# A change to a kernel

A Trainium2 kernel in raw Bass. Each change is traced through the code before it is run; then its result is given, and at the end why.

## The inputs

From the reference program:

~~~python
kernel_name = 'mk_metaformer_d1_conv_nhwc128_r2_3d5edc'
_drawn_inputs = setup_inputs
def setup_inputs(seed: int=0):
    np.random.seed(seed)
    _w = jnp.asarray
    def _rec_inputs():
        import jax
        import jax.numpy as jnp
        _gk = jax.random.key(seed)
        x = -0.0003972 + 0.9999 * jax.random.normal(jax.random.fold_in(_gk, 1), (1, 160, 160, 64), jnp.float32)
        return x
    x = _rec_inputs()
    def _L0_conv_setup():
        import jax, jax.numpy as jnp
        import numpy as np
        B, N, D, H, DH = (1, 160, 64, 4, 32)
        INNER = H * DH
        key = jax.random.key(seed)
        ks = jax.random.split(key, 7)
        sd = D ** (-0.5)
        return {'pairwise_repr': jax.random.normal(ks[0], (B, N, N, D), dtype=jnp.float32), 'mask': jnp.ones((B, N), dtype=bool), 'Wq': jax.random.normal(ks[1], (D, INNER), dtype=jnp.float32) * sd, 'Wk': jax.random.normal(ks[2], (D, INNER), dtype=jnp.float32) * sd, 'Wv': jax.random.normal(ks[3], (D, INNER), dtype=jnp.float32) * sd, 'Wg': jax.random.normal(ks[4], (D, INNER), dtype=jnp.float32) * sd, 'Wo': jax.random.normal(ks[5], (INNER, D), dtype=jnp.float32) * INNER ** (-0.5), 'Wb': jax.random.normal(ks[6], (D, H), dtype=jnp.float32) * sd}
    _L0_conv_all = _L0_conv_setup()
    _L0_conv_in = {k: v for k, v in _L0_conv_all.items() if k in ('mask', 'Wq', 'Wk', 'Wv', 'Wg', 'Wo', 'Wb')}
    del _L0_conv_all
    def _L0_ffn_setup():
        import jax, jax.numpy as jnp
        import numpy as np
        B, N, D, C, E, K = (8, 4096, 64, 64, 8, 2)
        key = jax.random.key(seed)
        k0, k1, k2 = jax.random.split(key, 3)
        x = jax.random.normal(k0, (B, N, D), dtype=jnp.float32)
        router_w = jax.random.normal(k1, (D, E), dtype=jnp.float32) * 0.05
        router_b = jnp.zeros((E,), dtype=jnp.float32)
        expert_w = jax.random.normal(k2, (E, D, C), dtype=jnp.float32) * (1.0 / np.sqrt(D))
        expert_b = jnp.zeros((E, C), dtype=jnp.float32)
        return {'x': x, 'router_w': router_w, 'router_b': router_b, 'expert_w': expert_w, 'expert_b': expert_b}
    _L0_ffn_all = _L0_ffn_setup()
    _L0_ffn_in = {k: v for k, v in _L0_ffn_all.items() if k in ('router_w', 'router_b', 'expert_w', 'expert_b')}
    del _L0_ffn_all
    return {'x': x, 'L0_conv_mask': _L0_conv_in['mask'], 'L0_conv_Wq': _L0_conv_in['Wq'], 'L0_conv_Wk': _L0_conv_in['Wk'], 'L0_conv_Wv': _L0_conv_in['Wv'], 'L0_conv_Wg': _L0_conv_in['Wg'], 'L0_conv_Wo': _L0_conv_in['Wo'], 'L0_conv_Wb': _L0_conv_in['Wb'], 'L0_ffn_router_w': _L0_ffn_in['router_w'], 'L0_ffn_router_b': _L0_ffn_in['router_b'], 'L0_ffn_expert_w': _L0_ffn_in['expert_w'], 'L0_ffn_expert_b': _L0_ffn_in['expert_b']}
def setup_inputs(seed=0):
    import zlib
    import numpy as np
    out = dict(_drawn_inputs(seed))
    spreads = {'L0_ffn_router_b': (0.0, 0.1), 'L0_ffn_expert_b': (0.0, 0.1)}
    factors = {}
    for name, (base, spread) in spreads.items():
        noise = np.random.default_rng([zlib.crc32(name.encode()), seed]).standard_normal(out[name].shape)
        drawn = base * np.exp(spread * noise) if base else spread * noise
        out[name] = jnp.asarray(drawn.astype(out[name].dtype))
    for name, factor in factors.items():
        out[name] = (out[name] * factor).astype(out[name].dtype)
    return out
~~~

## The kernel

This version passes the check below. Parts that the changes do not touch are left out, as marked.

~~~python
from contextlib import ExitStack
import concourse.bass as bass
from concourse import mybir
ALU = mybir.AluOpType
ACT = mybir.ActivationFunctionType
AX = mybir.AxisListType
F32 = mybir.dt.float32
F16 = mybir.dt.float16
P = 128
N = 160
D = 64
H = 4
DH = 32
E = 8
RG = 4
TG = RG * N
T = TG // P
GROUPS = N // RG
PAIRS = GROUPS // 2
# ... lines 20 to 23 left out
UP = 16.0
SCALE = DH ** -0.5
# ... lines 26 to 28 left out
def need(eng, sem, value):
    if isinstance(value, int) and value <= 0:
        return
    eng.wait_ge(sem, value)
def build(nc, x, WqT, WkT, Wv, Wg, Wo, Wb, router_w, router_b, expert_w, expert_b, mask, out):
    with ExitStack() as ctx:
        def sb(name, shape, dt=F32):
            return ctx.enter_context(nc.sbuf_tensor(name, shape, dt))
        def sem(name):
            return ctx.enter_context(nc.semaphore(name))
        ps_scores = [[ctx.enter_context(nc.psum_tensor(f"ps_scores{a}{b}", [P, 512], F32))
# ... lines 40 to 53 left out
        w_raw = sb("w_raw", [P, 844])
        w_hi = sb("w_hi", [P, 844], F16)
        w_lo = sb("w_lo", [P, 844], F16)
        qk_raw = sb("qk_raw", [P, 2, P])
        g_hi = sb("g_hi", [P, H, P], F16)
        g_lo = sb("g_lo", [P, H, P], F16)
        rb = sb("rb", [P, T, E])
        eb_raw = sb("eb_raw", [P, T, D])
        eb_hi = sb("eb_hi", [P, T, D], F16)
        eb_diff = sb("eb_diff", [P, T, D])
        eb_sel = sb("eb_sel", [P, T, D], F16)
        is_lo = sb("is_lo", [P, 2])
# ... lines 66 to 68 left out
        V0, G0, X0, R0, B0, O0 = 0, 128, 256, 768, 776, 780
# ... lines 70 to 79 left out
        mask_u8 = sb("mask_u8", [P, N], mybir.dt.uint8)
        pen = sb("pen", [P, N])
        xs_mask = [sb(f"xs_mask{a}", [P, TG], F16) for a in range(2)]
# ... lines 83 to 116 left out
        wb_loaded, w_loaded, const_ready = sem("wb_loaded"), sem("w_loaded"), sem("const_ready")
        wprep, wb_ready, gprod_done, w_ready = sem("wprep"), sem("wb_ready"), sem("gprod_done"), sem("w_ready")
# ... lines 119 to 131 left out
        g_done, g_evac = sem("g_done"), sem("g_evac")
        av_done, og_done, ogh_done, ogl_done = sem("av_done"), sem("og_done"), sem("ogh_done"), sem("ogl_done")
        wo_done, x1_done = sem("wo_done"), sem("x1_done")
# ... lines 135 to 138 left out
        e_done, prod_done, mix_step, cb_done, yall_done, res_done = (
            sem("e_done"), sem("prod_done"), sem("mix_step"), sem("cb_done"), sem("yall_done"), sem("res_done"))
# ... lines 141 to 146 left out
        def pairs_loop(eng, body, first, end):
            with eng.Fori(0, (end - first) // 2) as i:
                body(i * 2 + first, first % 2)
                body(i * 2 + (first + 1), 1 - first % 2)
# ... lines 151 to 168 left out
        N_WLOAD = 2 * 4 + 3 + T + 3 * T + 1
        @KE.sync
        def _(sp):
            def at(g, size):
                return g * size if isinstance(g, int) else sp.snap(g * size)
            def load_x(m, a):
                start = at(m, 2 * TG * D)
                need(sp, lnA, 3 * m - 3)
                sp.dma_start(xin[a][:], x_flat[bass.ds(start, 2 * TG * D)].rearrange("(p t d) -> p t d", p=P, t=T2)).then_inc(x_loaded[a], 16)
            def keep_xs(m, a):
                start = at(m, 2 * TG)
                sp.wait_ge(xs_made, m + 1)
                sp.dma_start(xs_all[:, bass.ds(start, 2 * TG)], xs_pair[a][:]).then_inc(xs_kept[a], 16)
            def store_bias(m, a):
                start = at(m, 2 * P * N)
                sp.wait_ge(b_evac, m + 1)
                sp.dma_start(b_flat[bass.ds(start, 2 * P * N)].rearrange("(k p j) -> p k j", k=2, p=P), b_stage[a][:]).then_inc(b_written[a], 16)
            for m in range(2):
                load_x(m, m)
            for half_ in range(2):
                sp.dma_start(w_raw[64 * half_:64 * half_ + 64, B0:B0 + 4], Wb).then_inc(wb_loaded, 16)
            ld = lambda dst, src: sp.dma_start(dst, src).then_inc(w_loaded, 16)
            for half_ in range(2):
                rows = slice(64 * half_, 64 * half_ + 64)
                ld(w_raw[rows, V0:V0 + 128], Wv)
                ld(w_raw[rows, G0:G0 + 128], Wg)
                ld(w_raw[rows, X0:X0 + 512].rearrange("p (e c) -> p e c", e=E), expert_w.rearrange("e d c -> d e c"))
                ld(w_raw[rows, R0:R0 + 8], router_w)
                load_x(2 + half_, half_)
            ld(w_raw[:, O0:O0 + 64], Wo)
            ld(qk_raw[:, 0, :], WqT)
            ld(qk_raw[:, 1, :], WkT)
            ld(mask_u8[D:P, :], mask.broadcast_to([P - D, N]))
            load_x(4, 0)
            keep_xs(0, 0)
            for t in range(T):
                ld(rb[:, t, :], router_b.rearrange("(a e) -> a e", a=1).broadcast_to([P, E]))
            load_x(5, 1)
            keep_xs(1, 1)
            store_bias(0, 0)
            sp.wait_ge(const_ready, 1)
            def load_eb(part):
# ... lines 211 to 223 stand in the diff
                store_bias(n - 4, n % 2)
                if n == PAIRS + 1:
                    for a in range(2):
                        sp.wait_ge(b_written[a], 16 * (P // (2 * RG) // 2))
                    sp.dma_start(bias32[:, 0:H, :], b_dram[0:P, 0:H, :]).then_inc(b_loaded[0], 16)
            def load_xs(g, a):
                start = at(g, TG)
                need(sp, s_done, 8 * (g - 1))
                sp.dma_start(xs[a][:], xs_all[:, bass.ds(start, TG)]).then_inc(xs_loaded[a], 16)
                sp.dma_start(xs_mask[a][0:D, :], xs_all[0:D, bass.ds(start, TG)]).then_inc(xs_loaded[a], 16)
            load_xs(0, 0)
            load_xs(1, 1)
            for a in range(2):
                sp.wait_ge(b_written[a], 16 * (PAIRS // 2))
            for h in range(H):
                sp.dma_start(bias32[32 * h:32 * h + 32, H, :], b_dram[P:N, h, :]).then_inc(b_loaded[1], 16)
            def load_res(g, a):
                start = at(g, TG * D)
                need(sp, x1_done, g - 1)
                sp.dma_start(xin[a][:, 0:T], tokens(x_flat, start)).then_inc(x_loaded[a], 16)
            def store(g, a):
                start = at(g, TG * D)
                sp.wait_ge(res_done, g + 1)
                sp.dma_start(tokens(out_flat, start), res[a][:]).then_inc(res_stored[a], 16)
            for a in range(2):
                sp.wait_ge(xs_kept[a], 16 * (PAIRS // 2))
# ... lines 250 to 258 left out
            pairs_loop(sp, phase2, 4, GROUPS)
            for g in range(GROUPS - 4, GROUPS):
                store(g, g % 2)
            for a in range(2):
                sp.wait_ge(res_stored[a], 16 * (GROUPS // 2))
        @KE.gpsimd
        def _(pool):
            pool.memset(eb_raw[:], 0.0).then_inc(const_ready, 1)
# ... lines 267 to 272 left out
            pool.memset(is_lo[:], 0.0).then_inc(const_ready, 1)
# ... lines 274 to 280 left out
            pool.affine_select(out=is_lo[:, 1:2], in_=is_lo[:, 1:2], compare_op=ALU.is_ge, fill=1.0, base=-80,
                               pattern=[[0, 1]], channel_multiplier=1).then_inc(const_ready, 1)
            def ln_scale(g, a, w, sums, step, eps, own):
                pool.wait_ge(sums, g + 1)
                pool.tensor_tensor(ln_v[a][:, 0:w], ln_s[a][:, 2, 0:w], eps[:, 0:w], ALU.add).then_inc(own, 1)
# ... lines 286 to 289 left out
                pool.tensor_tensor(xn[a][:, 0:w], xc[a][:, 0:w], ln_s[a][:, 3, 0:w].unsqueeze(2).broadcast_to([P, w, D]),
                                   ALU.mult).then_inc(own, 1)
            def phase1(n, a, do):
                if do[1]: ln_scale(n - 1, 1 - a, T2, lnS, lo_ready, eps1, lnP)
            run_phase1(pool, phase1)
            def norm_main(g, r):
# ... lines 296 to 298 left out
                pool.tensor_tensor(pn_main[a][:], probs[a][:, 0:H, 0:P],
                                   rinv[a][:, 0:H].unsqueeze(2).broadcast_to([P, H, P]), ALU.mult).then_inc(pnm_done, 1)
            def og_low(g, r):
                pool.wait_ge(ogh_done, 4 * g + r + 1)
                pool.tensor_tensor(og_lo[:, N * r:N * r + N], og[:, N * r:N * r + N], og_hi[:, N * r:N * r + N],
                                   ALU.subtract).then_inc(ogl_done, 1)
            def mix(g, t):
                a, b = t % 2, 15 * g + 3 * t
                pool.wait_ge(prod_done, 5 * g + t + 1)
                pool.tensor_tensor(add1[a][:], prod[a][:, 0:4, :], prod[a][:, 4:8, :], ALU.add).then_inc(mix_step, 1)
                pool.wait_ge(mix_step, b + 1)
                pool.tensor_tensor(add2[a][:], add1[a][:, 0:2, :], add1[a][:, 2:4, :], ALU.add).then_inc(mix_step, 1)
                pool.wait_ge(mix_step, b + 2)
                if t == 0:
                    need(pool, yall_done, g)
                pool.tensor_tensor(ymix[:, t, :], add2[a][:, 0, :], add2[a][:, 1, :], ALU.add).then_inc(mix_step, 1)
            def step(n, a, do):
                att, wo, ex, fin, _ = do
                for r in range(RG):
                    if wo: og_low(n - 1, r)
# ... lines 319 to 329 stand in the diff
            def square(g, a, w, src_done, sums, own):
                act.wait_ge(src_done, 3 * g + 3)
                need(act, sums, g - 1)
                act.activation(sq[a][:, 0:w], xc[a][:, 0:w], ACT.Square).then_inc(own, 1)
            def high(g, a, w, scaled, transposed, own):
                act.wait_ge(scaled, 3 * g + 3)
# ... lines 336 to 345 left out
            def phase1(n, a, do):
                if do[0]: square(n, a, T2, lnA, lnS, sq_done)
                if do[2]: make_xs(n - 2, a)
                if do[1]: high(n - 1, 1 - a, T2, lnP, t1_done, hi_ready)
            run_phase1(act, phase1)
            def exp(n, r, u):
# ... lines 352 to 355 left out
                for k in range(k0, k1):
                    e = act.activation(probs[a][:, k, :], ps_scores[a][u][:, (k - k0) * N:(k - k0 + 1) * N], ACT.Exp,
                                       bias=negmax[a][:, k:k + 1], accum_out=psum_row[a][:, k:k + 1])
                e.then_inc(exp_done, 1)
            def pt_alpha(n, r):
# ... lines 361 to 363 left out
                act.activation(pt_main[a][:, :, 0:P], ps_pt[:].rearrange("j (h i) -> j h i", h=H),
# ... lines 365 to 371 left out
            def y_high(g, c, h):
                act.wait_ge(y_done, 8 * g + 4 * c + h + 1)
                need(act, s_done, 8 * (g - 1) + 4 * (c + 1))
                act.activation(y_hi[c][:, h, :], ps_y[:, 0:CH], ACT.Copy, scale=1.0 / UP).then_inc(yhi_done, 1)
# ... lines 376 to 379 left out
            def keep_v(n, a):
                act.wait_ge(v_done, n + 1)
                need(act, av_done, 4 * (n - 1))
                act.activation(v_main[a][:], ps_m[:].rearrange("j (r e) -> j r e", r=RG), ACT.Copy,
                               scale=1.0 / UP).then_inc(v_evac, 1)
            def tanh_gate(n, a, c):
                act.wait_ge(g_done, 2 * n + c + 1)
                need(act, og_done, 4 * (n - 1))
                act.activation(gate[a][:, CH * c:CH * c + CH], ps_m[:, 0:CH], ACT.Tanh,
                               scale=0.5 / UP).then_inc(g_evac, 1)
# ... lines 390 to 393 left out
            def router_exp(g):
                act.wait_ge(rt_step, 21 * g + 12)
                act.activation(rs[:, 5, :], rs[:, 4, :], ACT.Exp, scale=1.0 / UP).then_inc(rt_exp, 1)
            def keep_coef(g):
                act.wait_ge(ct_done, g + 1)
                act.activation(c_t[:], ps_m16[:, 0:P], ACT.Copy).then_inc(ct_evac, 1)
            def step(n, a, do):
                att, wo, ex, fin, more = do
                for r in range(RG):
                    g1, r1, on1 = back(n, r, 1, do)
                    g2, r2, on2 = back(n, r, 2, do)
                    g3, r3, on3 = back(n, r, 3, do)
# ... lines 406 to 412 stand in the diff
                    if att: exp(n, r, 0)
                    if r == 2 and ex: keep_xs2(n - 2)
                    if on2: pt_alpha(g2, r2)
# ... lines 416 to 421 stand in the diff
                    if r == 1 and more: y_high(n + 1, 0, 0)
                    if r == 2 and more: y_high(n + 1, 0, 3)
                    if on3: og_high(g3, r3)
                    if r == 0 and att: tanh_gate(n, a, 1)
                    if r == 3 and ex: router_exp(n - 2)
            for h in range(H):
# ... lines 428 to 430 left out
        def _(dve):
            made = [0]
            def prep(ins):
                ins.then_inc(wprep, 1)
                made[0] += 1
                dve.wait_ge(wprep, made[0])
            for c in range(2):
                prep(dve.memset(y_lo[c][D:P, :, :], 32768.0))
            prep(dve.memset(wb[:], 0.0))
            dve.wait_ge(const_ready, N_CONST)
            for h in range(H):
                prep(dve.memset(headmask[32 * h:32 * h + 32, h:h + 1], 1.0 / UP))
            prep(dve.tensor_copy(ident16[:], ident[:]))
            dve.wait_ge(wb_loaded, 32)
            prep(dve.tensor_scalar(wb[:, 0, 0:H], w_raw[:, B0:B0 + H], UP, None, ALU.mult))
            prep(dve.scalar_tensor_tensor(out=wb[:, 1, 0:H], in0=w_raw[:, B0:B0 + H], scalar=UP, in1=wb[:, 0, 0:H],
                                          op0=ALU.mult, op1=ALU.subtract))
            dve.nop().then_inc(wb_ready, 1)
            def total(g, a, w, src, own):
                dve.tensor_reduce(ln_s[a][:, 0, 0:w], src[a][:, 0:w], AX.X, ALU.add).then_inc(own, 1)
            def mean(g, a, w, own):
                dve.wait_ge(own, 3 * g + 1)
                dve.tensor_scalar(ln_s[a][:, 1, 0:w], ln_s[a][:, 0, 0:w], -1.0 / D, None, ALU.mult).then_inc(own, 1)
            def center(g, a, w, src, own, used_by_square, used_by_scale):
# ... lines 455 to 457 left out
                dve.tensor_tensor(xc[a][:, 0:w], src[a][:, 0:w], ln_s[a][:, 1, 0:w].unsqueeze(2).broadcast_to([P, w, D]),
                                  ALU.add).then_inc(own, 1)
            def sum_squares(g, a, w, squared, scaled, own):
                dve.wait_ge(squared, g + 1)
                need(dve, scaled, 3 * (g - 1))
                dve.tensor_reduce(ln_s[a][:, 2, 0:w], sq[a][:, 0:w], AX.X, ALU.add).then_inc(own, 1)
            def low(g, a, w, high_done, own):
# ... lines 465 to 470 stand in the diff
                    total(n, a, T2, xin, lnA)
                if do[1]: sum_squares(n - 1, 1 - a, T2, sq_done, lnP, lnS)
                if do[0]: mean(n, a, T2, lnA)
                if do[2]: low(n - 2, a, T2, hi_ready, lo_ready)
                if do[0]: center(n, a, T2, xin, lnA, sq_done, lnP)
                if do[3]:
                    dve.wait_ge(b_done, n - 2)
# ... lines 478 to 506 stand in the diff
                prep(dve.tensor_tensor(bias_lo[:, part], bias32[:, part], bias_hi[:, part], ALU.subtract))
            dve.nop().then_inc(b_ready, 1)
            def row_max(n, r, u):
                a, k0, k1 = r % 2, (0, 3)[u], (3, NT)[u]
                i = 8 * n + 2 * r + u
                dve.wait_ge(s_done, i + 1)
                dve.tensor_reduce(negmax[a][:, k0:k1],
                                  ps_scores[a][u][:, 0:(k1 - k0) * N].rearrange("i (k j) -> i k j", j=N),
                                  AX.X, ALU.max, negate=True).then_inc(max_done, 1)
            def norm_rest(n, r):
# ... lines 517 to 523 left out
                dve.tensor_scalar(pn_pack[a][:], probs[a][:, H, :], rinv[a][:, H:NT], None, ALU.mult).then_inc(pnr_done, 1)
                dve.tensor_tensor(pn_rest[a][:], probs[a][:, 0:H, P:N],
                                  rinv[a][:, 0:H].unsqueeze(2).broadcast_to([P, H, REST]), ALU.mult).then_inc(pnr_done, 1)
# ... lines 527 to 531 left out
            def y_low(g, c, h):
                i = 8 * g + 4 * c + h
                dve.wait_ge(yhi_done, i + 1)
                dve.scalar_tensor_tensor(out=y_lo[c][0:D, h, :], in0=ps_y[0:D, 0:CH], scalar=1.0 / UP,
                                         in1=y_hi[c][0:D, h, :], op0=ALU.mult, op1=ALU.subtract).then_inc(ylo_done, 1)
            def gated(n, r, a):
                q = 4 * n + r
                dve.wait_ge(av_done, q + 1)
                dve.wait_ge(g_evac, 2 * n + 2)
                need(dve, ogl_done, q - 3)
                dve.scalar_tensor_tensor(out=og[:, N * r:N * r + N], in0=gate[a][:, N * r:N * r + N], scalar=1.0,
                                         in1=ps_o[:, 0:N], op0=ALU.add, op1=ALU.mult).then_inc(og_done, 1)
            def keep_v_rest(n, a):
                dve.wait_ge(vr_done, n + 1)
                need(dve, av_done, 4 * (n - 1))
                dve.tensor_tensor(v_bd[a][:],
                                  ps_m[:, 0:RG * DH].rearrange("j (r e) -> j r e", r=RG).unsqueeze(2).broadcast_to([P, RG, H, DH]),
                                  headmask[:].unsqueeze(1).unsqueeze(3).broadcast_to([P, RG, H, DH]),
                                  ALU.mult).then_inc(vr_evac, 1)
            def attention_out(g, a):
                dve.wait_ge(wo_done, g + 1)
                dve.wait_ge(x_loaded[a], 4 * GROUPS + 8 * g + 16 - 8 * a)
                need(dve, res_done, g - 1)
                dve.scalar_tensor_tensor(out=x1[a][:], in0=ps_m[:, 0:T * D].rearrange("p (t d) -> p t d", t=T),
                                         scalar=0.5 / UP, in1=xin[a][:, 0:T], op0=ALU.mult, op1=ALU.add).then_inc(x1_done, 1)
                dve.wait_ge(x1_done, g + 1)
                total(g, a, T, x1, ln2A)
                mean(g, a, T, ln2A)
                center(g, a, T, x1, ln2A, sq2_done, ln2P)
            wide = lambda v: v.unsqueeze(2).broadcast_to([P, T, E])
            def route(g, steps):
                L, tt, red = lg[:], dve.tensor_tensor, dve.tensor_reduce
                flat = coef[:].rearrange("p t e -> p (t e)")
                for k in steps:
                    if k == 0:
                        dve.wait_ge(rt_done, g + 1)
                        tt(L, ps_m[:, 0:T * E].rearrange("p (t e) -> p t e", t=T), rb[:], ALU.add).then_inc(lg_done, 1)
                        continue
                    if k == 1:
                        dve.wait_ge(lg_done, g + 1)
                    else:
                        dve.wait_ge(rt_step, 21 * g + k - 1)
                    if k == 13:
                        dve.wait_ge(rt_exp, g + 1)
                    if k == 1: i = red(rs[:, 0, :], L, AX.X, ALU.max)
                    if k == 2: i = tt(rt[:, 0], L, wide(rs[:, 0, :]), ALU.is_equal)
                    if k == 3: i = tt(rt[:, 1], rt[:, 0], order[:], ALU.mult)
                    if k == 4: i = red(rs[:, 1, :], rt[:, 1], AX.X, ALU.max)
                    if k == 5: i = tt(rt[:, 2], rt[:, 1], wide(rs[:, 1, :]), ALU.is_equal)
                    if k == 6: i = dve.scalar_tensor_tensor(out=rt[:, 3], in0=rt[:, 2], scalar=-FAR, in1=L,
                                                            op0=ALU.mult, op1=ALU.add)
                    if k == 7: i = red(rs[:, 2, :], rt[:, 3], AX.X, ALU.max)
                    if k == 8: i = tt(rt[:, 4], rt[:, 3], wide(rs[:, 2, :]), ALU.is_equal)
                    if k == 9: i = tt(rt[:, 5], rt[:, 4], order[:], ALU.mult)
                    if k == 10: i = red(rs[:, 3, :], rt[:, 5], AX.X, ALU.max)
                    if k == 11: i = tt(rt[:, 6], rt[:, 5], wide(rs[:, 3, :]), ALU.is_equal)
                    if k == 12: i = tt(rs[:, 4, :], rs[:, 2, :], rs[:, 0, :], ALU.subtract)
                    if k == 13: i = dve.tensor_scalar(rs[:, 6, :], rs[:, 5, :], 1.0, None, ALU.add)
                    if k == 14: i = dve.reciprocal(rs[:, 7, :], rs[:, 6, :])
                    if k == 15: i = tt(rs[:, 8, :], rs[:, 5, :], rs[:, 7, :], ALU.mult)
                    if k == 16: i = tt(rt[:, 7], rt[:, 2], wide(rs[:, 7, :]), ALU.mult)
                    if k == 17: i = tt(rt[:, 0], rt[:, 6], wide(rs[:, 8, :]), ALU.mult)
                    if k == 18: i = tt(coef[:], rt[:, 7], rt[:, 0], ALU.add)
                    if k == 19: i = dve.tensor_copy(c_stack[:, 0:40], flat)
                    if k == 20: i = tt(c_stack[:, 40:80], flat, c_stack[:, 0:40], ALU.subtract)
                    if k == 21: i = dve.tensor_copy(c_stack[:, 80:120], c_stack[:, 0:40])
                    i.then_inc(rt_step, 1)
            def weigh(g, t):
                a = t % 2
                dve.wait_ge(e_done, 5 * g + t + 1)
                if t == 0:
                    dve.wait_ge(rt_step, 21 * g + 18)
                if t >= 2:
                    dve.wait_ge(mix_step, 15 * g + 3 * (t - 2) + 1)
                dve.tensor_tensor(prod[a][:], ps_m[:].rearrange("p (e c) -> p e c", e=E),
                                  coef[:, t, :].unsqueeze(2).broadcast_to([P, E, D]), ALU.mult).then_inc(prod_done, 1)
            def finish(g, a):
                dve.wait_ge(cb_done, g + 1)
                dve.wait_ge(mix_step, 15 * g + 15)
                dve.tensor_tensor(yall[:], ps_m[:, 0:T * D].rearrange("p (t d) -> p t d", t=T), ymix[:], ALU.add).then_inc(yall_done, 1)
                dve.wait_ge(yall_done, g + 1)
                need(dve, res_stored[a], 8 * g - 8 * a)
                dve.scalar_tensor_tensor(out=res[a][:], in0=yall[:], scalar=1.0 / UP, in1=x1[a][:],
                                         op0=ALU.mult, op1=ALU.add).then_inc(res_done, 1)
            def step(n, a, do):
                att, wo, ex, fin, more = do
                b = 1 - a
                for r in range(RG):
                    g1, r1, on1 = back(n, r, 1, do)
# ... lines 621 to 627 stand in the diff
                    if on2: turn_rest(g2, r2)
# ... lines 629 to 654 stand in the diff
        @KE.tensor
        def _(pe):
            mm = pe.matmul
            def turn(slabs, a, banks):
                for t in range(slabs):
                    last = pe.transpose(banks[t // T][:, P * (t % T):P * (t % T) + P],
                                        hl[a][:, t, :, :].rearrange("p s d -> p (s d)"), ident16[:])
                return last
            def bias_of(m, a):
                need(pe, b_evac, m - 1)
                pe.wait_ge(xs_made, m + 1)
                for k in range(2):
                    for r in range(RG):
                        cols = xs_pair[a][:, N * (RG * k + r):N * (RG * k + r) + N]
                        o = ps_bias[a][32 * r:32 * r + 32, N * k:N * k + N]
# ... lines 670 to 676 stand in the diff
                    pe.wait_ge(lo_ready, n - 1)
# ... lines 678 to 688 stand in the diff
                if c == 0 and h == 0:
                    pe.wait_ge(xs_loaded[a], 16 * g + 32 - 16 * a)
                need(pe, ylo_done, i)
                cols = xs[a][:, CH * c:CH * c + CH]
                mm(ps_y[:, 0:CH], lhsT=g_hi[:, h, :], rhs=cols, start=True, stop=False)
                mm(ps_y[:, 0:CH], lhsT=g_lo[:, h, :], rhs=cols, start=False, stop=True).then_inc(y_done, 1)
            def scores(n, r, u, a):
# ... lines 696 to 698 left out
                full, part = xs[a][:, N * r:N * r + N], xs_mask[a][:, N * r:N * r + N]
                for k in ((0, 1, 2), (3,))[u]:
                    o = ps_scores[r % 2][u][:, (k % 3) * N:(k % 3) * N + N]
                    mm(o, lhsT=y_hi[c][:, k, off:off + P], rhs=full, start=True, stop=False)
                    mm(o, lhsT=y_lo[c][:, k, off:off + P], rhs=part, start=False, stop=False)
                    mm(o, lhsT=ident16[:], rhs=bias_hi[:, k, :], start=False, stop=False)
                    last = mm(o, lhsT=ident16[:], rhs=bias_lo[:, k, :], start=False, stop=True)
                if u == 1:
                    for h in range(H):
                        o = ps_scores[r % 2][1][32 * h:32 * h + 32, N:2 * N]
                        mm(o, lhsT=y_hi[c][:, h, off + P:off + N], rhs=full, start=True, stop=False)
                        mm(o, lhsT=y_lo[c][:, h, off + P:off + N], rhs=part, start=False, stop=False)
                    o = ps_scores[r % 2][1][:, N:2 * N]
                    mm(o, lhsT=ident16[:], rhs=bias_hi[:, H, :], start=False, stop=False)
                    last = mm(o, lhsT=ident16[:], rhs=bias_lo[:, H, :], start=False, stop=True)
                last.then_inc(s_done, 1)
            def alpha(n, r):
# ... lines 716 to 718 left out
                for h in range(H):
# ... lines 720 to 728 left out
            def attend(n, r, a, more_beta):
# ... lines 730 to 742 left out
                mm(ps_o[:, 0:N], lhsT=v_bd[a][:, r].rearrange("j h e -> j (h e)"), rhs=pt_pack[b][:], start=False, stop=True).then_inc(av_done, 1)
            reader = [None, 0]
            def take_m(sem_, value):
                if reader[0] is not None:
                    need(pe, *reader)
                reader[:] = sem_, value
# ... lines 749 to 764 left out
            def project_gate(n, a, c):
                take_m(g_evac, 2 * n + c + 1)
                cols = xs[a][:, CH * c:CH * c + CH]
                mm(ps_m[:, 0:CH], lhsT=w_hi[:, G0:G0 + P], rhs=cols, start=True, stop=False)
                mm(ps_m[:, 0:CH], lhsT=w_lo[:, G0:G0 + P], rhs=cols, start=False, stop=True).then_inc(g_done, 1)
# ... lines 770 to 773 left out
            def router(g):
                take_m(lg_done, g + 1)
                pe.wait_ge(xs2_done, g + 1)
                for t in range(T):
                    mm(ps_m[:, E * t:E * t + E], lhsT=xs2[:, t, :], rhs=w_hi[:, R0:R0 + E], start=True, stop=False)
                    last = mm(ps_m[:, E * t:E * t + E], lhsT=xs2[:, t, :], rhs=w_lo[:, R0:R0 + E], start=False, stop=True)
                last.then_inc(rt_done, 1)
            def project_out(g):
                take_m(x1_done, g + 1)
                pe.wait_ge(ogl_done, 4 * g + 4)
                for t in range(T):
                    o = ps_m[:, D * t:D * t + D]
                    mm(o, lhsT=og_hi[:, t:TG:T], rhs=w_hi[:, O0:O0 + D], start=True, stop=False)
                    mm(o, lhsT=og_hi[:, t:TG:T], rhs=w_lo[:, O0:O0 + D], start=False, stop=False)
                    last = mm(o, lhsT=og_lo[:, t:TG:T], rhs=w_hi[:, O0:O0 + D], start=False, stop=True)
                last.then_inc(wo_done, 1)
            def experts(g, t):
                take_m(prod_done, 5 * g + t + 1)
                mm(ps_m[:], lhsT=xs2[:, t, :], rhs=w_hi[:, X0:X0 + 512], start=True, stop=False)
                mm(ps_m[:], lhsT=xs2[:, t, :], rhs=w_lo[:, X0:X0 + 512], start=False, stop=True).then_inc(e_done, 1)
            def turn_coef(g):
                take_m(ct_evac, g + 1)
                pe.wait_ge(rt_step, 21 * g + 21)
                pe.transpose(ps_m16[:, 0:P], c_stack[:], ident16[:]).then_inc(ct_done, 1)
            def expert_bias(g):
                take_m(yall_done, g + 1)
                pe.wait_ge(ct_evac, g + 1)
                for t in range(T):
                    last = mm(ps_m[:, D * t:D * t + D], lhsT=c_t[:], rhs=eb_sel[:, t, :], start=True, stop=True)
                last.then_inc(cb_done, 1)
# ... lines 804 to 842 stand in the diff
            run_steps(pe, step)
_INS = ["x", "WqT", "WkT", "Wv", "Wg", "Wo", "Wb", "router_w", "router_b", "expert_w", "expert_b", "mask"]
def kernel(x, L0_conv_mask, L0_conv_Wq, L0_conv_Wk, L0_conv_Wv, L0_conv_Wg, L0_conv_Wo, L0_conv_Wb,
           L0_ffn_router_w, L0_ffn_router_b, L0_ffn_expert_w, L0_ffn_expert_b):
    import numpy as np
    import concourse.bacc as bacc
# ... lines 849 to 863 left out
~~~

## The check

Each version is built for the chip and then run in the instruction-level simulator with its race detector on. The run must end, and the outputs must be finite and agree with the reference within bounds. A version can fail by a data race, a semaphore race, a deadlock, NaN or inf, wrong values, a read of memory that it has not written, or a refusal by the build. The simulator fills memory that was never written with NaN and refuses most reads of bytes that still belong to an earlier tile.

## Change 1, to the kernel above

~~~diff
--- before.py
+++ after.py
@@ -211,13 +211,19 @@
                 for t in range(T):
                     ld(eb_raw[40 * part + 8 * t:40 * part + 8 * t + 8, t, :], expert_b)
             load_eb(0)
+            load_x(6, 0)
+            keep_xs(2, 0)
+            store_bias(1, 1)
+            load_eb(1)
+            load_x(7, 1)
+            keep_xs(3, 1)
+            store_bias(2, 0)
+            load_eb(2)
             def phase1(n, a):
                 load_x(n + 1, 1 - a)
                 keep_xs(n - 3, 1 - a)
                 store_bias(n - 4, a)
-            pairs_loop(sp, phase1, 5, PAIRS - 1)
-            load_eb(1)
-            load_eb(2)
+            pairs_loop(sp, phase1, 7, PAIRS - 1)
             for n in range(PAIRS - 1, PAIRS + 4):
                 if n + 1 < PAIRS: load_x(n + 1, 1 - n % 2)
                 if n - 3 < PAIRS: keep_xs(n - 3, 1 - n % 2)
@@ -319,11 +325,11 @@
                     g1, r1, on = back(n, r, 1, do)
                     if on: norm_main(g1, r1)
                     if r == 0 and ex: ln_scale(n - 2, a, T, ln2S, lo2_ready, eps2, ln2P)
-                    if r == 0 and fin: mix(n - 3, 0)
+                    if r == 1 and fin: mix(n - 3, 0)
                     if r == 1 and fin: mix(n - 3, 1)
-                    if r == 1 and fin: mix(n - 3, 2)
+                    if r == 2 and fin: mix(n - 3, 2)
                     if r == 2 and fin: mix(n - 3, 3)
-                    if r == 2 and fin: mix(n - 3, 4)
+                    if r == 3 and fin: mix(n - 3, 4)
             run_steps(pool, step)
         @KE.scalar
         def _(act):
@@ -406,7 +412,6 @@
                     if on1: exp(g1, r1, 1)
                     if r == 0 and att: keep_v(n, a)
                     if r == 0 and ex: square(n - 2, a, T, ln2A, ln2S, sq2_done)
-                    if r == 2 and fin: keep_coef(n - 3)
                     if r == 0 and att: y_high(n, 1, 0)
                     if r == 1 and att: y_high(n, 1, 3)
                     if r == 2 and more: y_high(n + 1, 0, 1)
@@ -416,6 +421,7 @@
                     if r == 0 and att: y_high(n, 1, 1)
                     if r == 2 and more: y_high(n + 1, 0, 2)
                     if on2: pt_beta(g2, r2)
+                    if r == 2 and fin: keep_coef(n - 3)
                     if r == 0 and att: tanh_gate(n, a, 0)
                     if r == 1 and ex: high(n - 2, a, T, ln2P, t2_done, hi2_ready)
                     if r == 0 and att: y_high(n, 1, 2)
@@ -465,6 +471,31 @@
                 dve.wait_ge(high_done, g + 1)
                 dve.scalar_tensor_tensor(out=hl[a][:, 0:w, 1, :], in0=xn[a][:, 0:w], scalar=ROOT_D, in1=hl[a][:, 0:w, 0, :],
                                          op0=ALU.mult, op1=ALU.subtract).then_inc(own, 1)
+            def weight_halves():
+                dve.wait_ge(w_loaded, 16 * N_WLOAD)
+                prep(dve.tensor_scalar(w_hi[:, 0:B0], w_raw[:, 0:B0], UP, None, ALU.mult))
+                prep(dve.tensor_scalar(w_hi[:, O0:O0 + D], w_raw[:, O0:O0 + D], UP, None, ALU.mult))
+                prep(dve.scalar_tensor_tensor(out=w_lo[:, 0:B0], in0=w_raw[:, 0:B0], scalar=UP, in1=w_hi[:, 0:B0],
+                                              op0=ALU.mult, op1=ALU.subtract))
+                prep(dve.scalar_tensor_tensor(out=w_lo[:, O0:O0 + D], in0=w_raw[:, O0:O0 + D], scalar=UP, in1=w_hi[:, O0:O0 + D],
+                                              op0=ALU.mult, op1=ALU.subtract))
+            def y_weights():
+                dve.wait_ge(gprod_done, H)
+                g_of = ps_scores[1][0][:].rearrange("p (h c) -> p h c", h=H)
+                prep(dve.tensor_scalar(g_hi[:], g_of, SCALE * UP, None, ALU.mult))
+                prep(dve.scalar_tensor_tensor(out=g_lo[:], in0=g_of, scalar=SCALE * UP, in1=g_hi[:], op0=ALU.mult, op1=ALU.subtract))
+                prep(dve.tensor_scalar(pen[D:P, :], mask_u8[D:P, :], -1.0, 65504.0, ALU.add, ALU.mult))
+                for a in range(2):
+                    prep(dve.tensor_copy(xs_mask[a][D:P, :].rearrange("p (r j) -> p r j", r=RG),
+                                         pen[D:P, :].unsqueeze(1).broadcast_to([P - D, RG, N])))
+                dve.nop().then_inc(w_ready, 1)
+            def expert_bias_halves():
+                prep(dve.tensor_scalar(rb[:], rb[:], UP, None, ALU.mult))
+                prep(dve.tensor_scalar(eb_hi[:], eb_raw[:], UP, None, ALU.mult))
+                prep(dve.scalar_tensor_tensor(out=eb_diff[:], in0=eb_raw[:], scalar=UP, in1=eb_hi[:], op0=ALU.mult, op1=ALU.subtract))
+                prep(dve.tensor_scalar(eb_diff[:], eb_diff[:], is_lo[:, 0:1], None, ALU.mult))
+                prep(dve.scalar_tensor_tensor(out=eb_sel[:], in0=eb_hi[:], scalar=is_lo[:, 1:2], in1=eb_diff[:],
+                                              op0=ALU.mult, op1=ALU.add))
             def phase1(n, a, do):
                 if do[0]:
                     dve.wait_ge(x_loaded[a], 8 * n + 16 - 8 * a)
@@ -478,29 +509,9 @@
                     need(dve, b_written[1 - a], 8 * (n - 3) - 8 * (1 - a))
                     dve.tensor_scalar(b_stage[1 - a][:], ps_bias[1 - a][:, 0:2 * N].rearrange("p (k j) -> p k j", k=2),
                                       1.0 / UP, None, ALU.mult).then_inc(b_evac, 1)
+                if not do[0]:
+                    (weight_halves, y_weights, expert_bias_halves)[n - PAIRS]()
             run_phase1(dve, phase1)
-            dve.wait_ge(w_loaded, 16 * N_WLOAD)
-            prep(dve.tensor_scalar(w_hi[:, 0:B0], w_raw[:, 0:B0], UP, None, ALU.mult))
-            prep(dve.tensor_scalar(w_hi[:, O0:O0 + D], w_raw[:, O0:O0 + D], UP, None, ALU.mult))
-            prep(dve.scalar_tensor_tensor(out=w_lo[:, 0:B0], in0=w_raw[:, 0:B0], scalar=UP, in1=w_hi[:, 0:B0],
-                                          op0=ALU.mult, op1=ALU.subtract))
-            prep(dve.scalar_tensor_tensor(out=w_lo[:, O0:O0 + D], in0=w_raw[:, O0:O0 + D], scalar=UP, in1=w_hi[:, O0:O0 + D],
-                                          op0=ALU.mult, op1=ALU.subtract))
-            dve.wait_ge(gprod_done, H)
-            g_of = ps_scores[1][0][:].rearrange("p (h c) -> p h c", h=H)
-            prep(dve.tensor_scalar(g_hi[:], g_of, SCALE * UP, None, ALU.mult))
-            prep(dve.scalar_tensor_tensor(out=g_lo[:], in0=g_of, scalar=SCALE * UP, in1=g_hi[:], op0=ALU.mult, op1=ALU.subtract))
-            prep(dve.tensor_scalar(pen[D:P, :], mask_u8[D:P, :], -1.0, 65504.0, ALU.add, ALU.mult))
-            for a in range(2):
-                prep(dve.tensor_copy(xs_mask[a][D:P, :].rearrange("p (r j) -> p r j", r=RG),
-                                     pen[D:P, :].unsqueeze(1).broadcast_to([P - D, RG, N])))
-            dve.nop().then_inc(w_ready, 1)
-            prep(dve.tensor_scalar(rb[:], rb[:], UP, None, ALU.mult))
-            prep(dve.tensor_scalar(eb_hi[:], eb_raw[:], UP, None, ALU.mult))
-            prep(dve.scalar_tensor_tensor(out=eb_diff[:], in0=eb_raw[:], scalar=UP, in1=eb_hi[:], op0=ALU.mult, op1=ALU.subtract))
-            prep(dve.tensor_scalar(eb_diff[:], eb_diff[:], is_lo[:, 0:1], None, ALU.mult))
-            prep(dve.scalar_tensor_tensor(out=eb_sel[:], in0=eb_hi[:], scalar=is_lo[:, 1:2], in1=eb_diff[:],
-                                          op0=ALU.mult, op1=ALU.add))
             for k, part in enumerate((slice(0, H), slice(H, NT))):
                 dve.wait_ge(b_loaded[k], (16, 16 * H)[k])
                 prep(dve.tensor_copy(bias_hi[:, part], bias32[:, part]))
@@ -621,7 +632,9 @@
                     g2, r2, on2 = back(n, r, 2, do)
                     g3, r3, on3 = back(n, r, 3, do)
                     if att: row_max(n, r, 0)
-                    if r == 1 and fin: weigh(n - 3, 1)
+                    if r == 0 and fin: route(n - 3, range(13, 15))
+                    if r == 1 and fin: weigh(n - 3, 0)
+                    if r == 2 and fin: weigh(n - 3, 4)
                     if r == 3 and ex: route(n - 2, range(1, 4))
                     if on1: norm_rest(g1, r1)
                     if r == 0 and ex: sum_squares(n - 2, a, T, sq2_done, ln2P, ln2S)
@@ -629,26 +642,27 @@
                     if r == 0 and att: y_low(n, 1, 0)
                     if r == 1 and att: y_low(n, 1, 3)
                     if r == 2 and more: y_low(n + 1, 0, 1)
+                    if r == 3 and fin: finish(n - 3, b)
                     if r == 3 and ex: route(n - 2, range(4, 7))
                     if att: row_max(n, r, 1)
+                    if r == 0 and fin: route(n - 3, range(15, 17))
                     if r == 0 and att: keep_v_rest(n, a)
-                    if r == 1 and fin: weigh(n - 3, 2)
-                    if r == 3 and ex: route(n - 2, range(7, 9))
-                    if r == 3 and wo: attention_out(n - 1, b)
-                    if r == 3 and ex: route(n - 2, range(9, 13))
+                    if r == 1 and fin: weigh(n - 3, 1)
+                    if r == 3 and ex: route(n - 2, range(7, 10))
                     if r == 0 and att: y_low(n, 1, 1)
                     if r == 2 and more: y_low(n + 1, 0, 2)
-                    if r == 1 and fin: weigh(n - 3, 3)
+                    if r == 0 and fin: route(n - 3, range(17, 20))
+                    if r == 1 and fin: weigh(n - 3, 2)
                     if r == 1 and ex: low(n - 2, a, T, hi2_ready, lo2_ready)
-                    if r == 2 and fin: finish(n - 3, b)
                     if on3: gated(g3, r3, a if r == 3 else b)
                     if r == 0 and att: y_low(n, 1, 2)
                     if r == 1 and more: y_low(n + 1, 0, 0)
                     if r == 2 and more: y_low(n + 1, 0, 3)
-                    if r == 1 and fin: weigh(n - 3, 4)
+                    if r == 0 and fin: route(n - 3, range(20, 22))
+                    if r == 1 and fin: weigh(n - 3, 3)
                     if r == 2 and ex: route(n - 2, range(0, 1))
-                    if r == 3 and ex: route(n - 2, range(13, 22))
-                    if r == 3 and ex: weigh(n - 2, 0)
+                    if r == 3 and ex: route(n - 2, range(10, 13))
+                    if r == 3 and wo: attention_out(n - 1, b)
             for h in range(H):
                 y_low(0, 0, h)
             run_steps(dve, step)
@@ -670,7 +684,14 @@
                         mm(o, lhsT=wb[:, 0, :], rhs=cols, start=True, stop=False)
                         last = mm(o, lhsT=wb[:, 1, :], rhs=cols, start=False, stop=True)
                 last.then_inc(b_done, 1)
+            def y_weights():
+                pe.wait_ge(w_loaded, 16 * N_WLOAD)
+                for h in range(H):
+                    need(pe, gprod_done, h)
+                    mm(ps_scores[1][0][:, P * h:P * h + P], lhsT=qk_raw[32 * h:32 * h + 32, 0, :],
+                       rhs=qk_raw[32 * h:32 * h + 32, 1, :], start=True, stop=True).then_inc(gprod_done, 1)
             def phase1(n, a, do):
+                if not do[0] and do[1]: y_weights()
                 if do[3]: bias_of(n - 3, 1 - a)
                 if do[2]:
                     need(pe, xs_made, n - 3)
@@ -678,11 +699,6 @@
                     turn(T2, a, turned16[a]).then_inc(t1_done, 1)
             pe.wait_ge(wb_ready, 1)
             run_phase1(pe, phase1)
-            pe.wait_ge(w_loaded, 16 * N_WLOAD)
-            for h in range(H):
-                need(pe, gprod_done, h)
-                mm(ps_scores[1][0][:, P * h:P * h + P], lhsT=qk_raw[32 * h:32 * h + 32, 0, :],
-                   rhs=qk_raw[32 * h:32 * h + 32, 1, :], start=True, stop=True).then_inc(gprod_done, 1)
             pe.wait_ge(w_ready, 1)
             def y_of(g, c, h, a):
                 i = 8 * g + 4 * c + h
@@ -804,39 +820,42 @@
             def step(n, a, do):
                 att, wo, ex, fin, more = do
                 b = 1 - a
-                if not isinstance(n, int) or n >= 3: reader[:] = prod_done, 5 * (n - 3) + 1
-                elif n == 2: reader[:] = x1_done, n - 1
-                elif n == 1: reader[:] = g_evac, 2 * n
+                if isinstance(n, int) and n == 1:
+                    reader[:] = g_evac, 2 * n
+                elif isinstance(n, int) and n == GROUPS + 2:
+                    reader[:] = yall_done, n - 3
+                elif not isinstance(n, int) or n > 1:
+                    reader[:] = x1_done, n - 1
                 for r in range(RG):
                     g2, r2, on2 = back(n, r, 2, do)
                     g3, r3, on3 = back(n, r, 3, do)
                     if att: scores(n, r, 0, a)
                     if r == 0 and att: project_v(n, a)
-                    if r == 1 and fin: experts(n - 3, 1)
-                    if r == 2 and fin: turn_coef(n - 3)
+                    if r == 1 and fin: experts(n - 3, 0)
+                    if r == 2 and fin: experts(n - 3, 4)
+                    if r == 3 and fin: expert_bias(n - 3)
                     if r == 0 and att: y_of(n, 1, 0, a)
                     if r == 1 and att: y_of(n, 1, 3, a)
                     if r == 2 and more: y_of(n + 1, 0, 1, b)
                     if att: scores(n, r, 1, a)
                     if r == 0 and att: project_v_rest(n, a)
-                    if r == 1 and fin: experts(n - 3, 2)
+                    if r == 1 and fin: experts(n - 3, 1)
                     if r == 2 and ex: turn2(n - 2, a)
-                    if r == 3 and wo: project_out(n - 1)
                     if on2: alpha(g2, r2)
                     if r == 0 and att: y_of(n, 1, 1, a)
                     if r == 2 and more: y_of(n + 1, 0, 2, b)
                     if on2: beta(g2, r2)
                     if r == 0 and att: project_gate(n, a, 0)
-                    if r == 1 and fin: experts(n - 3, 3)
-                    if r == 2 and fin: expert_bias(n - 3)
+                    if r == 1 and fin: experts(n - 3, 2)
+                    if r == 2 and fin: turn_coef(n - 3)
                     if on3: attend(g3, r3, a if r == 3 else b, on2)
                     if r == 0 and att: y_of(n, 1, 2, a)
                     if r == 1 and more: y_of(n + 1, 0, 0, b)
                     if r == 2 and more: y_of(n + 1, 0, 3, b)
                     if r == 0 and att: project_gate(n, a, 1)
-                    if r == 1 and fin: experts(n - 3, 4)
+                    if r == 1 and fin: experts(n - 3, 3)
                     if r == 2 and ex: router(n - 2)
-                    if r == 3 and ex: experts(n - 2, 0)
+                    if r == 3 and wo: project_out(n - 1)
             for h in range(H):
                 y_of(0, 0, h, 0)
             pe.wait_ge(b_ready, 1)
~~~

### Trace

1. Hunks, in order.
- SP: phase-1 trips n=5 and n=6 are written out, `load_eb(1)` goes between them and `load_eb(2)` after them, and the loop runs from 7. Touches `xin`, `xs_all`, `eb_raw`, `w_loaded`.
- Pool `step`: mix 0 moves to r=1, mixes 2 and 3 sit at r=2, mix 4 at r=3 (`prod`, `mix_step`, `ymix`).
- ACT `step`: `keep_coef` goes after `pt_beta` (`c_t`).
- DVE phase 1: three preparation blocks run in trips n=PAIRS..PAIRS+2.
- DVE `step`: route is split into 1-3, 4-6, 7-9, 10-12 and, in the next step, 13-21. `weigh`, `finish` and `attention_out` move.
- PE phase 1: `y_weights` runs in a drain trip and writes `ps_scores[1][0]`.
- PE `step`: the users of `ps_m` and the starting `reader` values are reordered.

2. SP loop. At n=5, a=1, the body would issue load_x(6,0), keep_xs(2,0), store_bias(1,1). At n=6 it would issue load_x(7,1), keep_xs(3,1), store_bias(2,0). The written-out lines match. From 7 to PAIRS-1=19 there are 12 trips, an even count starting at parity 1. `load_eb` still adds 3T transfers to `w_loaded`, so `16 * N_WLOAD` stands, and `const_ready` is awaited before `load_eb(0)`.

3. PE phase 1. `if not do[0] and do[1]: y_weights()` fires at n=20. Could `ps_scores[1][0]` share a bank with `turned16` or `ps_bias` while those are still live? Lines 40 to 53 are left out, so the printed code neither shows nor excludes it. On DVE the tuple index `[n - PAIRS]` runs 0, 1, 2 over the drain trips implied by `do[3]`.

4. Starting `reader` on PE. The last `ps_m` user of step n-1 is now `project_out(n-2)`, with value x1_done n-1, which matches. Step 0 ends at `project_gate(0,0,1)`, g_evac 2, matching `2 * n` at n=1. Step GROUPS+1 has no wo and ends at `expert_bias(GROUPS-2)`, yall_done GROUPS-1, matching `n - 3` at n=GROUPS+2.

5. Route halves. `router_exp(n-2)` waits for rt_step 21g+12, which DVE supplies at the end of r=3. Step k=13 in the next step's r=0 waits for rt_exp. `c_stack` is rewritten at k=19 only after `finish(g-1)` has waited on cb_done, which follows `turn_coef(g-1)` through ct_evac. Ordered.

6. `xs2` is one buffer. `experts(n-3,4)` now reads it at r=2, and `keep_xs2(n-2)` rewrites it at r=2. PE issues experts 4 before `turn2(n-2)`, and the Trainium skill's TensorE page says that matmuls complete in program order. Whether `keep_xs2` waits on turn2's semaphore lies in omitted lines, so that link is unseen.

7. `project_out(n-1)` now follows `attend(n,0)`. Does `og_high(n,0)` overwrite `og_hi[:, 0:160]` before it is read? Earlier PE order plus av_done covered this. Now a wait on wo_done is needed inside `og_high`, whose body is not printed. This remains open.

8. Now `prod` and the waits between DVE and Pool, at n=3, g=0.
- `weigh(0,0)` and `weigh(0,1)` have no mix wait.
- `weigh(0,2)`, late in r=1, waits for mix_step 1, supplied by mix 0. On Pool at r=1 the order is og_low(2,1), norm_main(3,0), mix 0, mix 1. DVE's `norm_rest(3,0)` comes earlier in its r=1 than weigh 2, so Pool can reach mix 0.
- `weigh(0,3)` waits for mix_step 4, from mix 1, also in Pool's r=1.
- `weigh(0,4)` waits for `15 * g + 3 * (t - 2) + 1` = 7. Mixes 0 and 1 make 6, so the seventh increment is the first add of mix 2.

9. Where is mix 2? The new line is `if r == 2 and fin: mix(n - 3, 2)`. In Pool's r=2 it stands behind `if wo: og_low(n - 1, r)` and `if on: norm_main(g1, r1)`, with (g1, r1) = (3,1). A Pool queue executes in order, so `norm_main(3,1)` must start first.

10. What does `norm_main(3,1)` need? It multiplies `probs[a]` by `rinv[a]`, a=1. The value of `rinv` depends on the row sums from `exp(3,1,1)`, which ACT issues at r=2 through `if on1: exp(g1, r1, 1)`. The visible ACT `exp` writes only `probs` and `psum_row`. The remaining per-row work is in DVE's `norm_rest`, which reads `rinv` after omitted lines 517 to 523. Its producing instruction is not printed, but of the DVE calls, `norm_rest(3,1)` is the one placed to produce it.

11. Where does DVE call `norm_rest(3,1)`? At r=2 the printed order is `row_max(n, r, 0)`, then `if r == 2 and fin: weigh(n - 3, 4)`, then `if on1: norm_rest(g1, r1)`. So weigh 4 stands ahead of it. `row_max` writes only `negmax`, and nothing in DVE's r=1 can hold the inverse, because exp(3,1,1) belongs to ACT's r=2.

12. The cycle: DVE stops at weigh(0,4) until mix_step 7; Pool's mix(0,2) stands behind norm_main(3,1); norm_main(3,1) needs rinv of (3,1); norm_rest(3,1) stands behind weigh(0,4). Before the change mix 2 stood in Pool's r=1, behind norm_main(3,0) only, and weigh 4 stood at the end of DVE's r=1, so the loop did not exist. Could Pool compute `rinv` itself in lines 296 to 298? Those three lines could in principle hold it, which keeps some doubt; the printed lines do not show it.

13. Remaining places. `finish(n-3)` at r=3 needs mix 4, behind norm_main(3,2); there `norm_rest` precedes `finish`, so it closes. `x1[b]` is read by `finish(n-3)` before `attention_out(n-1)` rewrites it, and `need(dve, res_done, g - 1)` orders that. `c_t` is rewritten after ct_done, which follows the previous expert_bias on PE.

14. Weighing. The wait cycle of steps 8 to 12 would be met at the first step with fin, n=3, on every schedule, given that `norm_rest` makes `rinv`. The possible overwrite of `og_hi` and the possible bank sharing in phase 1 rest on unseen lines and rank below it. The forecast is that the run stops with DVE, Pool and then the other engines waiting.

Verdict before the run: it deadlocks (chance of passing: 17 in 100).

### Result

The version deadlocked.

~~~text
DeadlockException: Deadlock detected!
simulate(): machine quiescent with 6 timeline(s) still parked — deadlock:
  Core 0: DVE waits for PL, PL waits for DVE.
  The program has branches, so an instruction said to be still to come may never run.
  Core 0: DVE is stuck at I-2626 (TensorTensor, kernel.py:617): mix_step (Sem171) is 6 and must be >= 7. PL I-523 (TensorTensor, kernel.py:314) adds 1 on each pass of its loop, and PL is stuck in that loop at I-554; 89 more instructions would add to it.
  Core 0: PL is stuck at I-554 (EventSemaphore, just before kernel.py:305): rinv_done (Sem135) is 13 and must be >= 14. DVE I-2461 (Reciprocal, kernel.py:531) adds 1 on each pass of its loop, and DVE is stuck in that loop at I-2626; 12 more instructions would add to it.
  Core 0: SP is stuck at I-6048 (FusedRegOps, just before kernel.py:249): x1_done (Sem154) is 2 and must be >= 3. DVE I-2764 (TensorScalarPtr, kernel.py:566) would add 1, but comes 65 instructions after I-2626, where DVE is stuck; 3 more instructions would add to it.
  Core 0: PE is stuck at I-4913 (EventSemaphore, just before kernel.py:674): prod_done (Sem170) is 4 and must be >= 5. DVE I-2552 (TensorTensor, kernel.py:617) adds 1 on each pass of its loop, and DVE is stuck in that loop at I-2626; 29 more instructions would add to it.
  Core 0: ACT is stuck at I-1476 (RegisterAlu, just before kernel.py:399): t2_done (Sem160) is 1 and must be >= 2. PE I-4918 (Matmult, kernel.py:674) would add 1, but comes 5 instructions after I-4913, where PE is stuck; 4 more instructions would add to it.
~~~

## Trying a fix

Steps 8 to 12 found it: DVE's `weigh` sits at `mix_step` 6 of 7, Pool at `rinv_done` 13 of 14, DVE's Reciprocal behind both. The repair puts `norm_rest` before tile 4's `weigh`, still ahead of `turn_rest`, leaving Pool's spread-out mixes alone.

~~~diff
--- before.py
+++ after.py
@@ -635,7 +635,7 @@
                     if r == 0 and fin: route(n - 3, range(13, 15))
                     if r == 1 and fin: weigh(n - 3, 0)
-                    if r == 2 and fin: weigh(n - 3, 4)
                     if r == 3 and ex: route(n - 2, range(1, 4))
                     if on1: norm_rest(g1, r1)
+                    if r == 2 and fin: weigh(n - 3, 4)
                     if r == 0 and ex: sum_squares(n - 2, a, T, sq2_done, ln2P, ln2S)
                     if on2: turn_rest(g2, r2)
~~~

`norm_rest(3, 1)` needs scores and exponentials that precede `turn2` and `keep_xs2`, so it can finish; then Pool reaches mix 2 and `weigh` gets `mix_step` 7. PE's `turn2`, waiting for `prod_done` 5, follows. No count changes. The hidden risk is `og_high` overwriting `og_hi` before the later `project_out` reads it, if its unprinted body lacks a `wo_done` wait; it ranks below a pass. Chance of passing: 80 in 100.

The patched version passed the check.

The pass confirms that the order of `norm_rest` and tile 4's `weigh` was the fault; the patched version was not run on a chip. The patch cures it. "DVE's Reciprocal behind both" needs care: in DVE's stream it stood behind the `weigh` alone, and Pool's wait was for it. Given up is the early `weigh`: it, and `turn2` on PE after it, now also follow `norm_rest`. By the printed order, mix 2 moved back to Pool's r=1 should break the cycle too, at the cost of a line of the change; that was not run.

## Why change 1 failed

The rule comes from the code and the message: each engine runs its stream in order, so a wait must not stand ahead of an instruction that its supplier needs. Before the change, mix 2 stood in Pool's r=1, behind `norm_main` of the row before. A chip would hang too, since the Trainium skill's architecture page gives each engine its own instruction stream, synchronized only through semaphores.

The trace in hindsight. The forecast was right, and steps 8 to 12 decided it. Step 10 inferred the producer of `rinv`, and step 12 left open that Pool makes it in left-out lines; the message settles this with DVE's Reciprocal. Steps 3, 6 and 7 rested on left-out lines (bank sharing, `keep_xs2`, `og_high`). The patched version keeps those orders and passed, so the simulator found no fault in them there; that says nothing of the chip.

To carry over. When calls are moved on engines that feed each other, write out the streams and check that no wait stands ahead of an instruction that its supplier must first have, directly or through other engines.
